# A change to a kernel

A Trainium2 kernel in raw Bass. Each change is traced through the code before it is run; then its result is given, and at the end why.

## The inputs

From the reference program:

~~~python
kernel_name = 'mk_vit_tower_postln_d2_tok_img768_r4_b79022'
~~~

The reference program's inputs, by name, type and shape:

~~~text
x: float32 [32, 3, 96, 96]
L0_tok_W: float32 [768, 192]
L0_tok_b: float32 [192]
L0_tok_positions: float32 [1, 192, 14, 14]
L0_tok_cls_embedding: float32 [1, 1, 192]
L0_attn_qkv_w: float32 [576, 192]
L0_attn_qkv_b: float32 [576]
L0_attn_ln_g: float32 [192]
L0_attn_ln_b: float32 [192]
L0_ffn_ln1_w: float32 [192]
L0_ffn_ln2_w: float32 [192]
L0_ffn_c_attn_w: float32 [576, 192]
L0_ffn_c_proj_w: float32 [192, 192]
L0_ffn_w_g: float32 [8, 192]
L0_ffn_c_fc: float32 [8, 192, 768]
L0_ffn_c_proj_e: float32 [8, 768, 192]
L1_attn_scale: float32 [12]
L1_attn_w_qkv: float32 [576, 192]
L1_attn_w_proj: float32 [192, 192]
L1_attn_b_proj: float32 [192]
L1_ffn_attn_q: float32 [4, 192, 768]
L1_ffn_attn_k: float32 [4, 192, 768]
L1_ffn_attn_v: float32 [4, 192, 768]
L1_ffn_attn_o: float32 [4, 768, 192]
L1_ffn_ffn_wi: float32 [4, 192, 768]
L1_ffn_ffn_wo: float32 [4, 768, 192]
L1_ffn_ln1: float32 [4, 192]
L1_ffn_ln2: float32 [4, 192]
L1_ffn_ln_f: float32 [192]
L1_ffn_rel_emb: float32 [32, 12]
L1_ffn_gate_w: float32 [2, 192, 8]
L1_ffn_moe_w1: float32 [2, 8, 192, 768]
L1_ffn_moe_w2: float32 [2, 8, 768, 192]
~~~

## The kernel

This version passes the check below. Parts that the changes do not touch are left out, as marked.

~~~python
from contextlib import ExitStack
import numpy as np
import concourse.bass as bass
from concourse import mybir
ALU = mybir.AluOpType
# ... lines 6 to 11 stand in the diff
B, CIN, IMGSZ, PATCH = 32, 3, 96, 16
GRID = IMGSZ // PATCH
NTOK = GRID * GRID + 1
C = 192
KC = C // 2
H = 12
IPG = 3
TG = IPG * NTOK
G = -(-B // IPG)
T = G * TG
T_REAL = B * NTOK
PD = CIN * PATCH * PATCH
PCH = PD // 128
F = 768
FC = F // 128
E = 8
TOP_K = 2
CAP = TOP_K * T_REAL // E
CAP += CAP % 2
LAYERS = 4
MOE_LAYERS = (1, 3)
NEG = -1.0e30
# ... lines 34 to 40 stand in the diff
class Att:
    def __init__(self, a):
        self.a = a
        self.t5 = a >= T5
        self.d = T5_D if self.t5 else SMALL_D
        self.rows = 64 if self.t5 else 32
        self.per_chunk = 128 // self.rows
        self.chunks = H // self.per_chunk
        self.items = self.chunks // 3
        self.proj = a != NEIGH
        self.pe_mask = not self.t5
        self.och = 128 if self.t5 else KC
# ... lines 53 to 60 left out
def stages():
    out = [("att", 0), ("att", 1), ("ffn", 0), ("att", 2)]
    for l in range(LAYERS):
        out += [("att", T5 + l), ("ffn", 1 + l)]
    return out
def ffn_runs(f):
    if f == 0:
        return list(range(E))
# ... lines 69 to 74 stand in the diff
        return [[("Q", g, j)] for j in range(s.items)] + [[("K", g, j)] for j in range(s.items)] + \
               [[("V", g, j)] for j in range(s.items)]
    out = []
# ... lines 78 to 86 left out
    for n in range(units + 3):
        g, u = divmod(n, 4)
        if u == 0:
# ... lines 90 to 99 left out
            if a in (NEIGH, DIAG) and g >= 3:
                fill.append([("N2", g - 3)])
            if g + 2 < G:
                fill.append([("A", g + 2)])
            count, given, gap = len(fill), 0, 0
# ... lines 105 to 110 stand in the diff
            steps.append([("PT", (n - 2) // 4, (n - 2) % 4)])
        if 3 <= n:
            steps.append([("PV", (n - 3) // 4, (n - 3) % 4)])
# ... lines 114 to 129 left out
    last = [G - 2, G - 1] if s.proj else []
    if s.proj and ("Y", G - 2) in out:
        last = [G - 1]
# ... lines 133 to 137 left out
def ffn_order(f):
    out = []
    runs = ffn_runs(f)
# ... lines 141 to 180 stand in the diff
                turned[key] = len(turned)
            if step[0] in ("TOK", "Y", "N2") or (st == ("att", NEIGH) and step[0] == "PV" and step[2] == 3) \
                    or (step[0] == "D" and step[1] == len(ffn_runs(st[1])) - 1):
# ... lines 184 to 198 stand in the diff
GAIN = {("att", 1): 0, ("ffn", 0): 1}
for _l in range(LAYERS):
    GAIN[("att", T5 + _l)] = 2 + 2 * _l
    GAIN[("ffn", 1 + _l)] = 3 + 2 * _l
NGAIN = 2 + 2 * LAYERS
WG = {0: 0, 2: 1, 4: 2}
QK_SMALL = 4 * 32 * 3
AWB_W = 4 * 2 * QK_SMALL + 2 * C
# ... lines 207 to 213 stand in the diff
            return ctx.enter_context(nc.sbuf_tensor(name, shape, dt))
        def ps(name, shape):
            return ctx.enter_context(nc.psum_tensor(name, shape, F32))
        def sem(name):
# ... lines 218 to 249 stand in the diff
        mv = sb("mv", [TG, NORM_RING, 2])
        var = sb("var", [TG, NORM_RING])
        rs = sb("rs", [TG, NORM_RING])
# ... lines 253 to 262 left out
        hot1 = sb("hot1", [TG, G, E])
        hot2 = sb("hot2", [TG, G, E])
        both = sb("both", [TG, G, E])
# ... lines 266 to 271 stand in the diff
        ps_pt = ps("ps_pt", [128, 512])
        ps_o = ps("ps_o", [128, 2, 512])
# ... lines 274 to 280 stand in the diff
        norm_done = sem("norm_done")
        pool_step = sem("pool_step")
        turn_full = sem("turn_full")
        xt_ready = sem("xt_ready")
        proj_full = sem("proj_full")
        proj_taken = [sem(f"proj_taken{i}") for i in range(2)]
        score_full = sem("score_full")
        score_taken = [sem(f"score_taken{i}") for i in range(2)]
        shifted = sem("shifted")
        prob_ready = sem("prob_ready")
        pt_full = sem("pt_full")
        pt_taken = sem("pt_taken")
        o_full = sem("o_full")
        o_ready = sem("o_ready")
        gap_ready = sem("gap_ready")
        egap_ready = sem("egap_ready")
        hot_ready = sem("hot_ready")
        gate_ready = sem("gate_ready")
        out_done = sem("out_done")
        dve_step = sem("dve_step")
        ident = const[:, K_IDENT:K_IDENT + TG]
        band = const[:, K_BAND:K_BAND + TG]
# ... lines 303 to 323 stand in the diff
                sp.dma_start(dst, src).then_inc(const_in, 16)
            def load_patch(g):
                if g >= PATCH_RING:
# ... lines 327 to 366 stand in the diff
            def proj_bank(key):
                n = PROJ[key]
                if n >= 2:
                    pe.wait_ge(proj_taken[n % 2], n // 2)
                return ps_proj[:, n % 2, :]
            def proj_out(key):
                n = PROJ[key]
                pe.wait_ge(proj_taken[n % 2], n // 2 + 1)
# ... lines 375 to 379 left out
            def turn(st, g):
                n = TURNED[(st, "A", g)]
                pe.wait_ge(norm_done, READY[(st, g)] + 1)
# ... lines 383 to 388 stand in the diff
                    for c in range(2):
                        last = pe.matmul(ps_turn[0:KC, (2 + c) * TG:(3 + c) * TG], src[:, g, c * KC:(c + 1) * KC],
                                         band, start=True, stop=True)
                last.then_inc(turn_full, 1)
            def att_step(st, step):
# ... lines 394 to 396 left out
                par = g % 2
# ... lines 398 to 400 left out
                elif kind == "TOK":
                    bank = proj_bank(key)
                    pe.wait_ge(patch_in[g % PATCH_RING], 16 * (g // PATCH_RING + 1))
# ... lines 404 to 406 left out
                    last.then_inc(proj_full, 1)
                elif kind in ("Q", "K"):
                    j = step[2]
                    bank = proj_bank(key)
                    pe.wait_ge(xt_ready, TURNED[(st, "A", g)] + 1)
# ... lines 412 to 427 stand in the diff
                                             stop=(n == len(terms) - 1))
                    last.then_inc(proj_full, 1)
                elif kind == "V":
                    j = step[2]
# ... lines 432 to 442 stand in the diff
                    u = step[2]
                    bank = score_bank(key)
                    if u == 0:
# ... lines 446 to 455 left out
                    last.then_inc(score_full, 1)
# ... lines 457 to 465 left out
                elif kind == "PV":
# ... lines 467 to 471 left out
                    for i, (c, p) in enumerate(s.heads(u)):
                        h = s.head(c, p)
                        at = (h % 6) * (s.d + 1)
                        last = pe.matmul(ps_o[0:TG, h // 6, at:at + s.d + 1], probt[:, u % 2, i, :], v[:, (a * G + g) % 3, h, :],
                                         start=True, stop=True, skip_group_check=True)
                    if u == 3:
                        last.then_inc(o_full, 1)
                elif kind == "OT":
# ... lines 480 to 483 left out
                    for i in range(n):
                        m = j * n + i
                        last = pe.transpose(bank[0:s.och, i * TG:(i + 1) * TG],
                                            o[:, par, m * s.och:(m + 1) * s.och], ident)
                    last.then_inc(proj_full, 1)
                elif kind == "Y":
                    bank = proj_bank(key)
# ... lines 491 to 501 stand in the diff
                f = st[1]
                kind = step[0]
                key = (st, *step)
                if kind == "A":
                    turn(st, step[1])
                elif kind == "L":
# ... lines 508 to 516 stand in the diff
                    pe.wait_ge(hot_ready, 1)
                    rhs = both[:].rearrange("p g e -> p (g e)")
                    pe.matmul(bank[0:TG, 0:G * E], before_m, rhs, start=True, stop=True)
                    pe.matmul(bank[0:TG, G * E:2 * G * E], ones_m, rhs, start=True, stop=True).then_inc(score_full, 1)
                elif kind == "U":
                    _, k, b, m = step
                    r = RUN0[f] + k
# ... lines 524 to 560 stand in the diff
                    (att_step if st[0] == "att" else ffn_step)(st, step)
        @block.scalar
        def _(act):
            def take_proj(key):
                n = PROJ[key]
                act.wait_ge(proj_full, n + 1)
                return ps_proj[:, n % 2, :], proj_taken[n % 2]
# ... lines 568 to 579 stand in the diff
                                              ps_turn[0:KC, 2 * TG:4 * TG].rearrange("p (c n) -> p c n", c=2), ACT.Copy)
                last.then_inc(xt_ready, 1)
            act.wait_ge(const_in, 16 * NCONST)
            act.wait_ge(setup_done, 1)
            gates = 0
            for st in stages():
                for step in order(st):
# ... lines 587 to 590 left out
                    elif kind in ("Q", "K"):
                        bank, taken = take_proj(key)
                        j = step[2]
                        dst = qt if kind == "Q" else kt
                        act.activation(dst[:, step[1] % 2, 3 * j:3 * j + 3, :],
                                       bank[:, 0:3 * TG].rearrange("p (c n) -> p c n", c=3), ACT.Copy).then_inc(taken, 1)
                    elif kind == "E":
                        _, g, u = step
                        a = st[1]
                        n = SCORE[(st, "S", g, u)]
                        if ATTS[a].t5:
                            act.wait_ge(shifted, unit(a - T5, g, u) + 1)
                        else:
                            act.wait_ge(score_taken[n % 2], n // 2 + 1)
                        act.activation(prob[:, unit(a, g, u) % 3, :, :], prob[:, unit(a, g, u) % 3, :, :], ACT.Exp).then_inc(prob_ready, 1)
                    elif kind == "PT":
                        _, g, u = step
                        act.wait_ge(pt_full, unit(st[1], g, u) + 1)
                        act.activation(probt[:, u % 2, :, :], ps_pt[0:TG, 0:3 * TG].rearrange("p (c n) -> p c n", c=3),
                                       ACT.Copy).then_inc(pt_taken, 1)
                    elif kind == "OT":
                        bank, taken = take_proj(key)
# ... lines 613 to 619 stand in the diff
                        gates += 1
                        act.wait_ge(gap_ready, gates)
                        act.activation(egap[:], gap[:], ACT.Exp).then_inc(egap_ready, 1)
# ... lines 623 to 632 stand in the diff
            def link(ins):
                steps[0] += 1
                ins.then_inc(pool_step, 1)
                pool.wait_ge(pool_step, steps[0])
            pool.wait_ge(const_in, 16 * NCONST)
            pool.wait_ge(setup_done, 1)
            for (st, kind, g), n in NORMS.items():
                m = n % NORM_RING
                v, r, t = var[:, m:m + 1], rs[:, m:m + 1], tmp[:, 0:1]
                pool.wait_ge(stats_ready, n + 1)
                for _ in range(3):
                    link(pool.tensor_tensor(t, r, r, ALU.mult))
# ... lines 645 to 651 stand in the diff
                    return pool.tensor_scalar(dst, src, r, None, ALU.mult)
                if kind == "TOK":
                    link(centred(xng, xg))
                    link(pool.tensor_tensor(xng, xng, row[:, R_LNG, :], ALU.mult))
# ... lines 656 to 668 left out
                elif st == ("att", CAUSAL):
                    last = centred(xng, xg)
                elif st == ("ffn", LAYERS):
                    link(scaled(xng, xg))
                    link(pool.tensor_tensor(xng, xng, row[:, R_LNF, :], ALU.mult))
# ... lines 674 to 679 stand in the diff
            steps = [0]
            def link(ins):
                steps[0] += 1
                ins.then_inc(dve_step, 1)
                dve.wait_ge(dve_step, steps[0])
            def tell(ins, which, value):
                ins.then_inc(which, 1)
                dve.wait_ge(which, value)
# ... lines 688 to 706 left out
            def take_proj(key):
                n = PROJ[key]
                dve.wait_ge(proj_full, n + 1)
                return ps_proj[:, n % 2, :], proj_taken[n % 2], n // 2 + 1
            def take_score(key):
                n = SCORE[key]
                dve.wait_ge(score_full, n + 1)
                return ps_score[:, n % 2, :], score_taken[n % 2], n // 2 + 1
            def softmax_shift(st, step, t5_units):
                a, (_, g, u) = st[1], step
                bank, taken, value = take_score((st, *step))
                scores = bank[0:TG, 0:3 * TG].rearrange("p (h k) -> p h k", h=3)
                dst = prob[:, unit(a, g, u) % 3, :, :]
# ... lines 720 to 723 left out
                ins = dve.tensor_tensor(dst, scores, negmax[:].unsqueeze(2).to_broadcast([TG, 3, TG]), ALU.add)
# ... lines 725 to 728 left out
            def divide(a, g):
                s = ATTS[a]
                dve.wait_ge(o_full, a * G + g + 1)
# ... lines 732 to 734 left out
                for b in range(2):
                    ins = dve.tensor_tensor(
# ... lines 737 to 742 left out
            dve.wait_ge(const_in, 16 * NCONST)
            link(dve.tensor_copy(identb[:], ident))
            for a, at in enumerate((K_BLOCK, K_CAUSAL, K_DIAG)):
                for i in range(3):
# ... lines 747 to 770 stand in the diff
                if st[0] == "att" and st[1] < T5:
                    scale_weights(st[1])
                for step in order(st):
                    kind = step[0]
                    key = (st, *step)
                    if kind == "TOK":
                        g = step[1]
                        bank, taken, value = take_proj(key)
# ... lines 779 to 789 stand in the diff
                        softmax_shift(st, step, 0)
                    elif kind == "PV" and step[2] == 3:
# ... lines 792 to 797 left out
                    elif kind == "Y":
                        g, a = step[1], st[1]
                        bank, taken, value = take_proj(key)
# ... lines 801 to 810 left out
                    elif kind == "N2":
                        g = step[1]
                        before = "PV" if st == ("att", NEIGH) else "Y" if st[0] == "att" else "D"
                        dve.wait_ge(norm_done, NORMS[(st, before, g)] + 1)
                        norm_slot((st, "N2", g))
                        rms = st == ("att", DIAG)
                        src = held[:, g, :] if st[0] == "ffn" else x[:, g, :]
                        start_norm((st, "N2", g), src, rms, RMS_EPS if rms else LN_EPS)
                    elif kind == "L":
                        g = step[1]
                        bank, taken, value = take_score(key)
# ... lines 822 to 831 left out
                    elif kind == "CNT":
                        bank, taken, value = take_score(key)
# ... lines 834 to 853 left out
                    elif kind == "D":
# ... lines 855 to 859 left out
                        if e < 0:
                            ins = dve.tensor_tensor(x[:, g, :], bank[0:TG, 0:C], x[:, g, :], ALU.add)
                        else:
                            ins = dve.scalar_tensor_tensor(out=x[:, g, :], in0=bank[0:TG, 0:C],
# ... lines 864 to 873 left out
def lay_out(inp):
# ... lines 875 to 879 left out
    patches = z.reshape(G, TG, PCH, 128).transpose(0, 3, 2, 1)
    def chunks(w, k):
        return w.reshape(-1, k, w.shape[-1]).transpose(1, 0, 2)
    def flat(w):
        return w.reshape(w.shape[0], -1)
    t = np.arange(TG)
    same = (t[:, None] // NTOK) == (t[None, :] // NTOK)
    const = np.zeros((TG, K_WIDTH), np.float32)
# ... lines 888 to 894 left out
    const[:, K_IOTA:] = np.tile(np.arange(E), G)
    edge = np.where((t % NTOK == 0) | (t % NTOK == NTOK - 1), 2.0, 3.0).astype(np.float32)[None]
    rows = np.zeros((TG, 6, C), np.float32)
# ... lines 898 to 904 left out
    for i in range(IPG):
        rows[i * NTOK, R_POS] = f["L0_tok_cls_embedding"][0, 0]
        rows[i * NTOK + 1:(i + 1) * NTOK, R_POS] = pos
        rows[i * NTOK + 1:(i + 1) * NTOK, R_TOKB] = f["L0_tok_b"]
    gains = np.zeros((NGAIN, C), np.float32)
# ... lines 910 to 917 stand in the diff
    n = np.abs(rel)
    me = nb // 2
    nf = np.maximum(n, 1).astype(np.float32)
    large = me + (np.log(nf / np.float32(me)) / np.float32(np.log(maxd / me)) * np.float32(nb - me)).astype(np.int32)
    buckets = (rel > 0) * nb + np.where(n < me, n, np.minimum(large, nb - 1))
    heads = [ATTS[T5].head(c, s) for u in range(4) for c, s in ATTS[T5].heads(u)]
    bias = np.zeros((TG, H, TG), np.float32)
# ... lines 925 to 937 left out
    aw_neigh = np.concatenate(
# ... lines 939 to 948 left out
    wo_t5 = np.stack([flat(chunks(f["L1_ffn_attn_o"][l], 128)) for l in range(LAYERS)])
    up, down = list(f["L0_ffn_c_fc"]), list(f["L0_ffn_c_proj_e"])
    for l in range(LAYERS):
        up.append(f["L1_ffn_ffn_wi"][l])
        down.append(f["L1_ffn_ffn_wo"][l])
# ... lines 954 to 969 stand in the diff
    out = nc.dram_tensor("out_dram", (T_REAL, C), F32, kind="ExternalOutput").ap()
    tower(nc, *args, out)
    r = run_bass_kernel_spmd(nc, [arrays], core_ids=[0])
    return r.results[0]["out_dram"].reshape(B, NTOK, C)
~~~

## The check

Each version is built for the chip and then run in the instruction-level simulator with its race detector on. The run must end, and the outputs must be finite and agree with the reference within bounds. A version can fail by a data race, a semaphore race, a deadlock, NaN or inf, wrong values, a read of memory that it has not written, or a refusal by the build. The simulator fills memory that was never written with NaN and refuses most reads of bytes that still belong to an earlier tile. The race detector takes semaphore waits and drains, with what follows from them, as order. Queue order serves between TensorE's matmuls and transposes, except in the row-tile case below; on another engine it does not order a compute instruction's write after an earlier compute instruction's read, whatever the distance. It also counts as data races, when nothing orders them, two engines on one PSUM bank and 32-partition quadrant, reads included; two matmuls from different row tiles of one tiling mode into one bank and quadrant; and two Pool instructions in which different Q7 cores both read or both write the same 16 partitions, the cores being counted from each operand's start partition. A wait on an engine's compute instruction covers its earlier compute instructions. Most reads of SBUF or PSUM bytes last written under another tensor's name are refused, padding included.

## Change 1, to the kernel above

~~~diff
--- before.py
+++ after.py
@@ -6,6 +6,7 @@
 ACT = mybir.ActivationFunctionType
 AX = mybir.AxisListType
 F32 = mybir.dt.float32
+F32R = mybir.dt.float32r
 BF16 = mybir.dt.bfloat16
 I32 = mybir.dt.int32
 U32 = mybir.dt.uint32
@@ -34,7 +35,11 @@
 LN_EPS, RMS_EPS = 1e-5, 1e-6
 SMALL_D = C // H
 T5_D = 64
-BLOCKS = [(0, 4), (4, 4), (8, 3)]
+BLOCKS = [(0, 3), (3, 3), (6, 3), (9, 2)]
+NB = len(BLOCKS)
+BLOCK_OF = [b for b, (g0, n) in enumerate(BLOCKS) for _ in range(n)]
+TP = TG + TG % 2
+CX = 2 * 128
 RSQRT_SEED = 1597463007.0
 NEIGH, CAUSAL, DIAG, T5 = 0, 1, 2, 3
 NATT = 3 + LAYERS
@@ -69,6 +74,11 @@
     return [-1] + (list(range(E)) if f - 1 in MOE_LAYERS else [])
 def is_moe(f):
     return f == 0 or f - 1 in MOE_LAYERS
+RUN0 = {0: 0}
+for _f in range(LAYERS):
+    RUN0[_f + 1] = RUN0[_f] + len(ffn_runs(_f))
+NRUNS = RUN0[LAYERS] + len(ffn_runs(LAYERS))
+FFN_AFTER = {CAUSAL: 0} | {T5 + l: 1 + l for l in range(LAYERS)}
 def att_order(a):
     s = ATTS[a]
     def qkv(g):
@@ -105,6 +115,8 @@
         steps = []
         if n < units:
             steps.append([("S", g, u)])
+        if n == 1 and a in FFN_AFTER:
+            out.append(("W", RUN0[FFN_AFTER[a]]))
         if 1 <= n <= units:
             steps.append([("E", (n - 1) // 4, (n - 1) % 4)])
         if 2 <= n < units + 2:
@@ -141,40 +153,47 @@
     before = []
     for k in range(len(runs)):
         for b, (g0, n) in enumerate(BLOCKS):
-            if k == 0 and not (f == 0 and b == 2):
+            if k == 0:
                 for g in range(g0, g0 + n):
                     out.append(("A", g))
                     if f == 0:
                         out.append(("L", g))
             if f == 0 and (k, b) == (0, 1):
                 out += [("U", k, b, m) for m in range(FC)]
-                for g in range(BLOCKS[2][0], G):
+                for g in range(g0 + n, G):
                     out += [("A", g), ("L", g)]
                 out += [("CNT",), ("GATE",)] + before
-                before = [("D", k, g) for g in range(g0, g0 + n)]
-                continue
-            for m in range(FC):
-                out.append(("U", k, b, m))
-                if m and before:
-                    out.append(before.pop(0))
+                before = []
+            else:
+                for m in range(FC):
+                    out.append(("U", k, b, m))
+                    if m and before:
+                        out.append(before.pop(0))
+                    if m == 0 and b == 1 and k + 1 < len(runs):
+                        out.append(("W", RUN0[f] + k + 1))
+            if f == 0 and (k, b) == (0, 1):
+                out.append(("W", RUN0[f] + 1))
             out += before
             before = [("D", k, g) for g in range(g0, g0 + n)]
-            if f and is_moe(f) and (k, b) == (0, 2):
+            if f and is_moe(f) and (k, b) == (0, NB - 1):
                 out += [("L", g) for g in range(G)] + [("GATE",)]
     out += before
     if f == LAYERS:
         out += [("N2", g) for g in range(G)]
-    return out
+    seen = set()
+    return [x for x in out if x not in seen and not seen.add(x)]
 def order(stage):
     return att_order(stage[1]) if stage[0] == "att" else ffn_order(stage[1])
 def numbered():
-    proj, score, turned, ready, norms = {}, {}, {}, {}, {}
+    proj, score, turned, ready, norms, hidden = {}, {}, {}, {}, {}, {}
     every = stages()
     for st, after in zip(every, every[1:] + [None]):
         for step in order(st):
             key = (st, *step)
             if step[0] in ("TOK", "Q", "K", "V", "OT", "Y", "U"):
                 proj[key] = len(proj)
+                if step[0] == "U":
+                    hidden[key] = len(hidden)
             elif step[0] in ("S", "L", "CNT", "D"):
                 score[key] = len(score)
             elif step[0] == "A":
@@ -184,15 +203,11 @@
                 g = step[2] if step[0] == "D" else step[1]
                 norms[(st, step[0], g)] = len(norms)
                 ready[(st if step[0] == "TOK" else after, g)] = len(norms) - 1
-    return proj, score, turned, ready, norms
-PROJ, SCORE, TURNED, READY, NORMS = numbered()
+    return proj, score, turned, ready, norms, hidden
+PROJ, SCORE, TURNED, READY, NORMS, HIDDEN = numbered()
 NORM_RING = 6
-RUN0 = {0: 0}
-for _f in range(LAYERS):
-    RUN0[_f + 1] = RUN0[_f] + len(ffn_runs(_f))
-NRUNS = RUN0[LAYERS] + len(ffn_runs(LAYERS))
 FW_RING = 2
-PATCH_RING = 3
+PATCH_RING = 2
 K_IDENT, K_BAND, K_BLOCK, K_CAUSAL, K_DIAG, K_BEFORE, K_ONES, K_IOTA = [TG * i for i in range(8)]
 K_WIDTH = 7 * TG + G * E
 R_LNG, R_LNB, R_BPROJ, R_LNF, R_POS, R_TOKB = range(6)
@@ -207,7 +222,7 @@
 AWC_W = 2 * 2 * QK_SMALL + 2 * C + 2 * C
 AWE_W = 3 * 2 * F
 WO_W = FC * C
-def tower(nc, patches, tok_w, consts, rows, gains, gates_w, head_scale, bias_src, edge,
+def tower(nc, patches, tok_w, consts, rows, gains, gains_ffn, gates_w, head_scale, bias_src, edge,
           aw_neigh, aw_causal, aw_diag, aw_t5, wo_t5, w1_all, w2_all, out):
     with ExitStack() as ctx:
         def sb(name, shape, dt=F32):
@@ -218,32 +233,35 @@
             return ctx.enter_context(nc.semaphore(name))
         x = sb("x", [TG, G, C])
         held = sb("held", [TG, G, C])
-        xn = sb("xn", [TG, G, C])
-        xt = sb("xt", [KC + 1, 2, T])
+        xn = sb("xn", [TG, G, CX])
+        xt = sb("xt", [KC + 1, 2, 2, TG])
+        xa_hi = sb("xa_hi", [128, G, TP], F32R)
+        xa_lo = sb("xa_lo", [128, G, TP], F32R)
+        xb = sb("xb", [128, G, TP], F32R)
         xband = sb("xband", [KC + 1, 2, 2, TG])
         patch = sb("patch", [128, PATCH_RING, PCH, TG])
         tokw = sb("tokw", [128, PCH, C])
         const = sb("const", [TG, K_WIDTH])
         row = sb("row", [TG, 6, C])
         gain = sb("gain", [KC, 2, NGAIN])
-        gatew = sb("gatew", [KC, 2, 3, E])
+        gainf = sb("gainf", [128, 2, 1 + LAYERS])
+        gatew = sb("gatew", [128, 2, 3, E])
+        gate_hi = sb("gate_hi", [128, 2, 3, E], F32R)
+        gate_lo = sb("gate_lo", [128, 2, 3, E], F32R)
         hscale = sb("hscale", [KC, QK_SMALL])
         identb = sb("identb", [TG, TG], BF16)
         maskb = sb("maskb", [TG, 3, 3, TG], BF16)
         relbias = sb("relbias", [TG, H, TG])
-        aw = sb("aw", [128, 2, AWE_W])
-        wo = sb("wo", [128, 2, WO_W])
-        w1 = sb("w1", [KC, FW_RING, 2 * F])
-        w2 = sb("w2", [128, FW_RING, FC * C])
-        qt = sb("qt", [128, 2, 6, TG])
-        kt = sb("kt", [128, 2, 6, TG])
-        v64 = sb("v64", [TG, 3, H, T5_D + 1])
+        aw_small = sb("aw_small", [KC + 1, AWB_W])
+        aw_big = sb("aw_big", [KC, AWE_W])
+        wo = sb("wo", [128, WO_W])
+        w1_in = sb("w1_in", [128, 2, F])
+        w2_in = sb("w2_in", [128, FC * C])
+        w1_hi = sb("w1_hi", [128, FW_RING, 2, F], F32R)
+        w1_lo = sb("w1_lo", [128, FW_RING, 2, F], F32R)
+        w2_hi = sb("w2_hi", [128, FW_RING, FC, C], F32R)
+        w2_lo = sb("w2_lo", [128, FW_RING, FC, C], F32R)
         v16 = sb("v16", [TG, 3, H, SMALL_D + 1])
-        prob = sb("prob", [TG, 3, 3, TG])
-        probt = sb("probt", [TG, 2, 3, TG])
-        o = sb("o", [TG, 2, F])
-        ot = sb("ot", [128, 2, 6, TG])
-        hid = sb("hid", [128, 2, FC, 4 * TG])
         negmax = sb("negmax", [TG, 3])
         rden = sb("rden", [TG, H])
         stat = sb("stat", [TG, 6])
@@ -266,6 +284,19 @@
         cnt = sb("cnt", [TG, 2, G, E])
         cw = sb("cw", [TG, G, E])
         onesr = sb("onesr", [1, 2])
+        with ExitStack() as att_only:
+            def sa(name, shape):
+                return att_only.enter_context(nc.sbuf_tensor(name, shape, F32))
+            qt = sa("qt", [128, 2, 6, TG])
+            kt = sa("kt", [128, 2, 6, TG])
+            v64 = sa("v64", [TG, 3, H, T5_D + 1])
+            prob = sa("prob", [TG, 3, 3, TG])
+            probt = sa("probt", [TG, 2, 3, TG])
+            o = sa("o", [TG, 2, F])
+            ot = sa("ot", [128, 6, TG])
+        hid_hi = sb("hid_hi", [128, 2, FC, 3 * TP], F32R)
+        hid_lo = sb("hid_lo", [128, 2, FC, 3 * TP], F32R)
+        hid = sb("hid", [128, 2, 3 * TP])
         ps_turn = ps("ps_turn", [128, 512])
         ps_proj = ps("ps_proj", [128, 2, 512])
         ps_score = ps("ps_score", [128, 2, 512])
@@ -274,7 +305,11 @@
         const_in = sem("const_in")
         patch_in = [sem(f"patch_in{i}") for i in range(PATCH_RING)]
         aw_in = [sem(f"aw_in{i}") for i in range(2)]
-        fw_in = [sem(f"fw_in{i}") for i in range(FW_RING)]
+        fw_in = sem("fw_in")
+        fw_hi = sem("fw_hi")
+        fw_ready = sem("fw_ready")
+        xhi_ready = sem("xhi_ready")
+        hid_ready = sem("hid_ready")
         setup_done = sem("setup_done")
         aw_scaled = sem("aw_scaled")
         stats_ready = sem("stats_ready")
@@ -303,21 +338,21 @@
         before_m = const[:, K_BEFORE:K_BEFORE + TG]
         ones_m = const[:, K_ONES:K_ONES + TG]
         iota = const[:, K_IOTA:K_IOTA + G * E].rearrange("p (g e) -> p g e", g=G)
-        def aw_part(slot, at, n):
-            return aw[:, slot, at:at + 2 * n].rearrange("p (c n) -> p c n", c=2)
-        def tokens(g, n=1):
-            return slice(g * TG, (g + n) * TG)
+        def aw_part(a, at, n):
+            w = aw_small if a in (NEIGH, DIAG) else aw_big
+            return w[:, at:at + 2 * n].rearrange("p (c n) -> p c n", c=2)
+        aw_uses = {NEIGH: 16, DIAG: 32, CAUSAL: 16} | {T5 + l: 16 + 32 * (l + 1) for l in range(LAYERS)}
         def v_of(a):
             return v64 if ATTS[a].t5 else v16
         def unit(a, g, u):
             return (a * G + g) * 4 + u
-        NCONST = 10
+        NCONST = 11
         def last_item(table, st):
             return max(n for key, n in table.items() if key[0] == st)
         block = ctx.enter_context(nc.Block())
         @block.sync
         def _(sp):
-            for dst, src in ((const[:], consts), (tokw[:], tok_w), (row[:], rows), (gain[:], gains),
+            for dst, src in ((const[:], consts), (tokw[:], tok_w), (row[:], rows), (gain[:], gains), (gainf[:], gains_ffn),
                              (gatew[:], gates_w), (hscale[:], head_scale), (relbias[:], bias_src),
                              (xband[KC:KC + 1, 0, 0, :], edge), (xband[KC:KC + 1, 1, 0, :], edge),
                              (onesr[:], consts[0:1, K_ONES:K_ONES + 2])):
@@ -327,40 +362,41 @@
                     sp.wait_ge(proj_full, PROJ[(("att", 0), "TOK", g - PATCH_RING)] + 1)
                 sp.dma_start(patch[:, g % PATCH_RING, :, :], patches[g]).then_inc(patch_in[g % PATCH_RING], 16)
             def load_aw(a):
-                if a >= 2:
-                    st = ("att", a - 2)
-                    sp.wait_ge(proj_full, last_item(PROJ, st) + 1)
+                before = {DIAG: NEIGH, T5: CAUSAL}.get(a, a - 1)
+                if a > CAUSAL:
+                    sp.wait_ge(proj_full, last_item(PROJ, ("att", before)) + 1)
+                    if a == DIAG:
+                        sp.wait_ge(o_full, (NEIGH + 1) * G)
                 src = (aw_neigh, aw_causal, aw_diag)[a] if a < T5 else aw_t5[a - T5]
-                sp.dma_start(aw[0:src.shape[0], a % 2, 0:src.shape[1]], src).then_inc(aw_in[a % 2], 16)
+                dst = aw_small if a in (NEIGH, DIAG) else aw_big
+                sp.dma_start(dst[0:src.shape[0], 0:src.shape[1]], src).then_inc(aw_in[a % 2 if a < T5 else 1], 16)
                 if a >= T5:
-                    sp.dma_start(wo[:, a % 2, :], wo_t5[a - T5]).then_inc(aw_in[a % 2], 16)
+                    sp.dma_start(wo[:], wo_t5[a - T5]).then_inc(aw_in[1], 16)
             def load_fw(r):
-                s = r % FW_RING
-                if r >= FW_RING:
-                    f = max(f for f in RUN0 if RUN0[f] <= r - FW_RING)
-                    k = r - FW_RING - RUN0[f]
-                    sp.wait_ge(score_full, SCORE[(("ffn", f), "D", k, G - 1)] + 1)
-                sp.dma_start(w1[:, s, :], w1_all[r]).then_inc(fw_in[s], 16)
-                sp.dma_start(w2[:, s, :], w2_all[r]).then_inc(fw_in[s], 16)
-            for g in range(PATCH_RING):
-                load_patch(g)
+                if r >= 1:
+                    sp.wait_ge(fw_ready, r)
+                sp.dma_start(w1_in[:].rearrange("p c n -> p (c n)"), w1_all[r]).then_inc(fw_in, 16)
+                sp.dma_start(w2_in[:], w2_all[r]).then_inc(fw_in, 16)
+            load_patch(0)
+            load_patch(1)
             load_aw(0)
             for g in range(PATCH_RING, G):
                 load_patch(g)
             load_aw(1)
-            for r in range(FW_RING):
-                load_fw(r)
+            load_fw(0)
             for st in stages():
-                if st[0] == "att" and st[1] + 2 < NATT:
-                    load_aw(st[1] + 2)
-                if st[0] == "ffn":
-                    for k in range(len(ffn_runs(st[1]))):
-                        if RUN0[st[1]] + k + FW_RING < NRUNS:
-                            load_fw(RUN0[st[1]] + k + FW_RING)
+                for step in order(st):
+                    if step[0] == "W" and step[1] + 1 < NRUNS:
+                        load_fw(step[1] + 1)
+                if st[0] == "att":
+                    a = st[1]
+                    after = {NEIGH: DIAG, CAUSAL: T5, DIAG: None}.get(a, a + 1)
+                    if after is not None and after < NATT:
+                        load_aw(after)
             for g in range(G):
                 n = min(TG, T_REAL - g * TG)
                 sp.wait_ge(norm_done, READY[(None, g)] + 1)
-                sp.dma_start(out[g * TG:g * TG + n, :], xn[0:n, g, :]).then_inc(out_done, 16)
+                sp.dma_start(out[g * TG:g * TG + n, :], xn[0:n, g, 0:C]).then_inc(out_done, 16)
             sp.wait_ge(out_done, 16 * G)
         @block.tensor
         def _(pe):
@@ -383,6 +419,11 @@
                 if n:
                     pe.wait_ge(xt_ready, n)
                 src = x if st == ("att", DIAG) else xn
+                if st[0] == "ffn":
+                    for c in range(2):
+                        last = pe.transpose(ps_turn[:, c * TP:c * TP + TG], src[:, g, c * 128:(c + 1) * 128], ident)
+                    last.then_inc(turn_full, 1)
+                    return
                 for c in range(2):
                     last = pe.transpose(ps_turn[0:KC, c * TG:(c + 1) * TG], src[:, g, c * KC:(c + 1) * KC], ident)
                 if st == ("att", NEIGH):
@@ -412,16 +453,16 @@
                     width = F if s.t5 else QK_SMALL
                     which = 0 if kind == "Q" else 1
                     if a == NEIGH:
-                        parts = [(aw_part(a % 2, (2 * which + i) * 2 * width, width), i) for i in range(2)]
+                        parts = [(aw_part(a, (2 * which + i) * 2 * width, width), i) for i in range(2)]
                     else:
-                        parts = [(aw_part(a % 2, which * 2 * width, width), 0)]
+                        parts = [(aw_part(a, which * 2 * width, width), 0)]
                     for i in range(3):
                         m = 3 * j + i
                         terms = []
                         for w, banded in parts:
                             for c in range(2):
                                 k = KC + 1 if a == NEIGH and c == 0 else KC
-                                src = xband[0:k, par, c, :] if banded else xt[0:k, c, tokens(g)]
+                                src = xband[0:k, par, c, :] if banded else xt[0:k, par, c, :]
                                 terms.append((w[0:k, c, m * 128:(m + 1) * 128], src))
                         for n, (w, src) in enumerate(terms):
                             last = pe.matmul(bank[:, i * TG:(i + 1) * TG], w, src, start=(n == 0),
@@ -432,11 +473,11 @@
                     bank = proj_bank(key)
                     width = F if s.t5 else C
                     at = (4 if s.t5 or a != NEIGH else 8) * (F if s.t5 else QK_SMALL)
-                    w = aw_part(a % 2, at, width)
+                    w = aw_part(a, at, width)
                     n = width // s.items
                     for c in range(2):
                         k = KC + 1 if a == NEIGH and c == 0 else KC
-                        last = pe.matmul(bank[0:TG, 0:n], xt[0:k, c, tokens(g)], w[0:k, c, j * n:(j + 1) * n],
+                        last = pe.matmul(bank[0:TG, 0:n], xt[0:k, par, c, :], w[0:k, c, j * n:(j + 1) * n],
                                          start=(c == 0), stop=(c == 1))
                     last.then_inc(proj_full, 1)
                 elif kind == "S":
@@ -491,11 +532,11 @@
                     for j in range(s.items):
                         proj_out((st, "OT", g, j))
                     if s.t5:
-                        w = wo[:, a % 2, :].rearrange("p (c n) -> p c n", c=FC)
+                        w = wo[:].rearrange("p (c n) -> p c n", c=FC)
                     else:
-                        w = aw_part(a % 2, 4 * QK_SMALL + 2 * C, C)
+                        w = aw_part(a, 4 * QK_SMALL + 2 * C, C)
                     for c in range(s.ochunks):
-                        last = pe.matmul(bank[0:TG, 0:C], ot[0:s.och, par, c, :], w[0:s.och, c, :],
+                        last = pe.matmul(bank[0:TG, 0:C], ot[0:s.och, c, :], w[0:s.och, c, :],
                                          start=(c == 0), stop=(c == s.ochunks - 1))
                     last.then_inc(proj_full, 1)
             def ffn_step(st, step):
@@ -508,9 +549,11 @@
                     g = step[1]
                     bank = score_bank(key)
                     pe.wait_ge(xt_ready, TURNED[(st, "A", g)] + 1)
-                    for c in range(2):
-                        last = pe.matmul(bank[0:TG, 0:E], xt[0:KC, c, tokens(g)], gatew[:, c, WG[f], :],
-                                         start=(c == 0), stop=(c == 1))
+                    terms = [(xa_hi, gate_hi, 0), (xa_hi, gate_lo, 0), (xa_lo, gate_hi, 0), (xb, gate_hi, 1),
+                             (xb, gate_lo, 1)]
+                    for i, (src, w, c) in enumerate(terms):
+                        last = pe.matmul(bank[0:TG, 0:E], src[:, g, 0:TG], w[:, c, WG[f], :], start=(i == 0),
+                                         stop=(i == len(terms) - 1))
                     last.then_inc(score_full, 1)
                 elif kind == "CNT":
                     bank = score_bank(key)
@@ -524,37 +567,36 @@
                     slot = r % FW_RING
                     bank = proj_bank(key)
                     if m == 0 and b == 0:
-                        pe.wait_ge(fw_in[slot], 32 * (r // FW_RING + 1))
+                        pe.wait_ge(fw_ready, r + 1)
                     g0, n = BLOCKS[b]
                     if m == 0 and k == 0:
                         pe.wait_ge(xt_ready, TURNED[(st, "A", g0 + n - 1)] + 1)
-                    w = w1[:, slot, :].rearrange("p (c n) -> p c n", c=2)
-                    for c in range(2):
-                        last = pe.matmul(bank[:, 0:n * TG], w[:, c, m * 128:(m + 1) * 128], xt[0:KC, c, tokens(g0, n)],
-                                         start=(c == 0), stop=(c == 1))
+                    terms = [(w1_hi, 0, xa_hi), (w1_hi, 0, xa_lo), (w1_lo, 0, xa_hi), (w1_hi, 1, xb), (w1_lo, 1, xb)]
+                    for i, (w, c, src) in enumerate(terms):
+                        last = pe.matmul(bank[:, 0:n * TP], w[:, slot, c, m * 128:(m + 1) * 128],
+                                         src[:, g0:g0 + n, :].rearrange("p g t -> p (g t)"), start=(i == 0),
+                                         stop=(i == len(terms) - 1))
                     last.then_inc(proj_full, 1)
                 elif kind == "D":
                     _, k, g = step
                     r = RUN0[f] + k
                     slot = r % FW_RING
                     bank = score_bank(key)
-                    b = min(g // 4, 2)
+                    b = BLOCK_OF[g]
                     if g == BLOCKS[b][0]:
-                        for m in range(FC - 2, FC):
-                            proj_out((st, "U", k, b, m))
-                    at = (g - BLOCKS[b][0]) * TG
-                    w = w2[:, slot, :].rearrange("p (c n) -> p c n", c=FC)
+                        pe.wait_ge(hid_ready, HIDDEN[(st, "U", k, b, FC - 1)] + 1)
+                    at = (g - BLOCKS[b][0]) * TP
                     for m in range(FC):
-                        last = pe.matmul(bank[0:TG, 0:C], hid[:, (3 * r + b) % 2, m, at:at + TG], w[:, m, :],
-                                         start=(m == 0), stop=(m == FC - 1))
+                        for i, (src, w) in enumerate(((hid_hi, w2_hi), (hid_hi, w2_lo), (hid_lo, w2_hi))):
+                            last = pe.matmul(bank[0:TG, 0:C], src[:, b % 2, m, at:at + TG], w[:, slot, m, :],
+                                             start=(m == 0 and i == 0), stop=(m == FC - 1 and i == 2))
                     last.then_inc(score_full, 1)
             pe.wait_ge(const_in, 16 * NCONST)
             pe.wait_ge(setup_done, 1)
             for st in stages():
                 if st[0] == "att":
                     a = st[1]
-                    uses = sum(32 if b >= T5 else 16 for b in range(a % 2, a + 1, 2))
-                    pe.wait_ge(aw_in[a % 2], uses)
+                    pe.wait_ge(aw_in[a % 2 if a < T5 else 1], aw_uses[a])
                     if a < T5:
                         pe.wait_ge(aw_scaled, a + 1)
                 for step in order(st):
@@ -568,12 +610,18 @@
             def turned(st, g):
                 n = TURNED[(st, "A", g)]
                 act.wait_ge(turn_full, n + 1)
+                if st[0] == "ffn":
+                    f = st[1]
+                    act.activation(xa_hi[:, g, 0:TG], ps_turn[:, 0:TG], ACT.Copy, scale=gainf[:, 0, f:f + 1])
+                    act.activation(xb[:, g, 0:TG], ps_turn[:, TP:TP + TG], ACT.Copy,
+                                   scale=gainf[:, 1, f:f + 1]).then_inc(xhi_ready, 1)
+                    return
                 if st in GAIN:
                     for c in range(2):
-                        last = act.activation(xt[0:KC, c, tokens(g)], ps_turn[0:KC, c * TG:(c + 1) * TG], ACT.Copy,
+                        last = act.activation(xt[0:KC, g % 2, c, :], ps_turn[0:KC, c * TG:(c + 1) * TG], ACT.Copy,
                                               scale=gain[:, c, GAIN[st]:GAIN[st] + 1])
                 else:
-                    last = act.activation(xt[0:KC, :, tokens(g)],
+                    last = act.activation(xt[0:KC, g % 2, :, :],
                                           ps_turn[0:KC, 0:2 * TG].rearrange("p (c n) -> p c n", c=2), ACT.Copy)
                     if st == ("att", NEIGH):
                         last = act.activation(xband[0:KC, g % 2, :, :],
@@ -613,7 +661,7 @@
                         _, g, j = step
                         s = ATTS[st[1]]
                         n = s.ochunks // s.items
-                        act.activation(ot[0:s.och, g % 2, j * n:(j + 1) * n, :],
+                        act.activation(ot[0:s.och, j * n:(j + 1) * n, :],
                                        bank[0:s.och, 0:n * TG].rearrange("p (c n) -> p c n", c=n),
                                        ACT.Copy).then_inc(taken, 1)
                     elif kind == "GATE":
@@ -623,10 +671,19 @@
                     elif kind == "U":
                         bank, taken = take_proj(key)
                         _, k, b, m = step
-                        r = RUN0[st[1]] + k
-                        n = BLOCKS[b][1] * TG
+                        n = BLOCKS[b][1] * TP
+                        h = HIDDEN[key]
                         func = ACT.Relu if ffn_runs(st[1])[k] < 0 else ACT.Gelu
-                        act.activation(hid[:, (3 * r + b) % 2, m, 0:n], bank[:, 0:n], func).then_inc(taken, 1)
+                        if h >= 2:
+                            act.wait_ge(hid_ready, h - 1)
+                        act.activation(hid[:, h % 2, 0:n], bank[:, 0:n], func)
+                        act.activation(hid_hi[:, b % 2, m, 0:n], bank[:, 0:n], func).then_inc(taken, 1)
+                    elif kind == "W":
+                        r = step[1]
+                        act.wait_ge(fw_in, 32 * (r + 1))
+                        act.activation(w1_hi[:, r % FW_RING, :, :], w1_in[:], ACT.Copy)
+                        act.activation(w2_hi[:, r % FW_RING, :, :].rearrange("p m c -> p (m c)"), w2_in[:],
+                                       ACT.Copy).then_inc(fw_hi, 1)
         @block.gpsimd
         def _(pool):
             steps = [0]
@@ -645,7 +702,7 @@
                     link(pool.tensor_tensor(t, t, v, ALU.mult))
                     link(pool.tensor_scalar(t, t, -0.5, 1.5, ALU.mult, ALU.add))
                     link(pool.tensor_tensor(r, r, t, ALU.mult))
-                mean, xg, xng = mv[:, m, 0:1], x[:, g, :], xn[:, g, :]
+                mean, xg, xng = mv[:, m, 0:1], x[:, g, :], xn[:, g, 0:C]
                 def centred(dst, src):
                     return pool.tensor_scalar(dst, src, mean, r, ALU.subtract, ALU.mult)
                 def scaled(dst, src):
@@ -674,6 +731,9 @@
                     last = pool.tensor_tensor(held[:, g, :], held[:, g, :], xng, ALU.add)
                 else:
                     last = scaled(xng, xg)
+                if kind == "Y" and st != ("att", DIAG):
+                    link(last)
+                    last = pool.tensor_copy(xn[:, g, C:CX], xn[:, g, 128:C])
                 last.then_inc(norm_done, 1)
         @block.vector
         def _(dve):
@@ -747,24 +807,31 @@
                     link(dve.tensor_copy(maskb[:, a, i, :], const[:, at:at + TG]))
             link(dve.tensor_tensor(relbias[:], relbias[:],
                                    const[:, K_BLOCK:K_BLOCK + TG].unsqueeze(1).to_broadcast([TG, H, TG]), ALU.add))
-            link(dve.memset(v64[:], 1.0))
             link(dve.memset(v16[:], 1.0))
-            link(dve.memset(xt[KC:KC + 1, 0, :], 1.0))
+            link(dve.memset(xt[KC:KC + 1, :, 0, :], 1.0))
+            for t in (xa_hi, xa_lo, xb):
+                link(dve.memset(t[:, :, TG:TP].bitcast(F32), 0.0))
+            link(dve.memset(w1_lo[64:128, :, 1, :].bitcast(F32), 0.0))
+            link(dve.memset(gate_lo[64:128, 1, :, :].bitcast(F32), 0.0))
+            link(dve.tensor_copy(gate_hi[:], gatew[:]))
+            link(dve.tensor_tensor(gate_lo[:, 0, :, :], gatew[:, 0, :, :], gate_hi[:, 0, :, :].bitcast(F32),
+                                   ALU.subtract))
+            link(dve.tensor_tensor(gate_lo[0:64, 1, :, :], gatew[0:64, 1, :, :], gate_hi[0:64, 1, :, :].bitcast(F32),
+                                   ALU.subtract))
             link(dve.tensor_tensor(row[:, R_POS, :], row[:, R_POS, :], row[:, R_TOKB, :], ALU.add))
             tell(dve.memset(rden[:], 0.0), setup_done, 1)
             def scale_weights(a):
-                dve.wait_ge(aw_in[a % 2], 16 * (a // 2 + 1))
+                dve.wait_ge(aw_in[a % 2], aw_uses[a])
                 n = 2 * QK_SMALL
-                k = KC + 1 if a == NEIGH else KC
                 if a == NEIGH:
                     s = float(SMALL_D) ** -0.5
-                    link(dve.tensor_scalar(aw[0:k, 0, 0:n], aw[0:k, 0, 0:n], 1.2 * s, None, ALU.mult))
-                    ins = dve.tensor_scalar(aw[0:k, 0, n:2 * n], aw[0:k, 0, n:2 * n], -0.2 * s, None, ALU.mult)
+                    link(dve.tensor_scalar(aw_small[:, 0:n], aw_small[:, 0:n], 1.2 * s, None, ALU.mult))
+                    ins = dve.tensor_scalar(aw_small[:, n:2 * n], aw_small[:, n:2 * n], -0.2 * s, None, ALU.mult)
                 elif a == CAUSAL:
-                    ins = dve.tensor_scalar(aw[0:k, 1, 0:n], aw[0:k, 1, 0:n], float(SMALL_D) ** -0.5, None, ALU.mult)
+                    ins = dve.tensor_scalar(aw_big[:, 0:n], aw_big[:, 0:n], float(SMALL_D) ** -0.5, None, ALU.mult)
                 else:
-                    w = aw_part(0, 0, QK_SMALL)[0:k]
-                    ins = dve.tensor_tensor(w, w, hscale[:].unsqueeze(1).to_broadcast([k, 2, QK_SMALL]), ALU.mult)
+                    w = aw_part(DIAG, 0, QK_SMALL)[0:KC]
+                    ins = dve.tensor_tensor(w, w, hscale[:].unsqueeze(1).to_broadcast([KC, 2, QK_SMALL]), ALU.mult)
                 tell(ins, aw_scaled, a + 1)
             gates = 0
             for st in stages():
@@ -779,11 +846,40 @@
                         tell(dve.tensor_tensor(x[:, g, :], bank[0:TG, 0:C], row[:, R_POS, :], ALU.add), taken, value)
                         norm_slot((st, "TOK", g))
                         start_norm((st, "TOK", g), x[:, g, :], False, LN_EPS)
+                    elif kind == "A" and st[0] == "ffn":
+                        g, f = step[1], st[1]
+                        n = TURNED[key]
+                        dve.wait_ge(xhi_ready, sum(1 for k, v in TURNED.items() if k[0][0] == "ffn" and v <= n))
+                        link(dve.scalar_tensor_tensor(
+                            out=xa_lo[:, g, 0:TG], in0=ps_turn[:, 0:TG], scalar=gainf[:, 0, f:f + 1],
+                            in1=xa_hi[:, g, 0:TG].bitcast(F32), op0=ALU.mult, op1=ALU.subtract))
+                        tell(dve.scalar_tensor_tensor(
+                            out=xb[64:128, g, 0:TG], in0=ps_turn[64:128, TP:TP + TG], scalar=gainf[64:128, 1, f:f + 1],
+                            in1=xb[64:128, g, 0:TG].bitcast(F32), op0=ALU.mult, op1=ALU.subtract), xt_ready, n + 1)
+                    elif kind == "W":
+                        r = step[1]
+                        dve.wait_ge(fw_hi, r + 1)
+                        slot = r % FW_RING
+                        link(dve.tensor_tensor(w1_lo[:, slot, 0, :], w1_in[:, 0, :],
+                                               w1_hi[:, slot, 0, :].bitcast(F32), ALU.subtract))
+                        link(dve.tensor_tensor(w1_lo[0:64, slot, 1, :], w1_in[0:64, 1, :],
+                                               w1_hi[0:64, slot, 1, :].bitcast(F32), ALU.subtract))
+                        tell(dve.tensor_tensor(w2_lo[:, slot, :, :].rearrange("p m c -> p (m c)"), w2_in[:],
+                                               w2_hi[:, slot, :, :].rearrange("p m c -> p (m c)").bitcast(F32),
+                                               ALU.subtract), fw_ready, r + 1)
+                    elif kind == "U":
+                        _, k, b, m = step
+                        n, h = BLOCKS[b][1] * TP, HIDDEN[key]
+                        dve.wait_ge(proj_taken[PROJ[key] % 2], PROJ[key] // 2 + 1)
+                        tell(dve.tensor_tensor(hid_lo[:, b % 2, m, 0:n], hid[:, h % 2, 0:n],
+                                               hid_hi[:, b % 2, m, 0:n].bitcast(F32), ALU.subtract), hid_ready, h + 1)
                     elif kind == "V":
                         _, g, j = step
                         bank, taken, value = take_proj(key)
                         s = ATTS[st[1]]
                         hs = H // s.items
+                        if s.t5:
+                            link(dve.memset(v64[:, (st[1] * G + g) % 3, j * hs:(j + 1) * hs, s.d:s.d + 1], 1.0))
                         tell(dve.tensor_copy(v_of(st[1])[:, (st[1] * G + g) % 3, j * hs:(j + 1) * hs, 0:s.d],
                                              bank[0:TG, 0:hs * s.d].rearrange("p (h d) -> p h d", h=hs)), taken, value)
                     elif kind == "S":
@@ -910,8 +1006,11 @@
     gains[0], gains[1] = f["L0_ffn_ln1_w"], f["L0_ffn_ln2_w"]
     gains[2::2], gains[3::2] = f["L1_ffn_ln1"], f["L1_ffn_ln2"]
     gains = gains.reshape(NGAIN, 2, KC).transpose(2, 1, 0)
-    gw = np.stack([f["L0_ffn_w_g"].T, f["L1_ffn_gate_w"][0], f["L1_ffn_gate_w"][1]])
-    gw = gw.reshape(3, 2, KC, E).transpose(2, 1, 0, 3)
+    def twice(w):
+        return np.stack([w[:128], np.concatenate([w[128:], w[128:]])], 1)
+    gains_ffn = twice(np.stack([f["L0_ffn_ln2_w"]] + list(f["L1_ffn_ln2"]), 1))
+    gw = np.stack([f["L0_ffn_w_g"].T, f["L1_ffn_gate_w"][0], f["L1_ffn_gate_w"][1]], 1)
+    gw = twice(gw.reshape(C, 3 * E)).reshape(128, 2, 3, E)
     hs = np.broadcast_to(np.repeat(f["L1_attn_scale"], 32)[None], (KC, QK_SMALL))
     rel = np.arange(NTOK)[None, :] - np.arange(NTOK)[:, None]
     nb, maxd = f["L1_ffn_rel_emb"].shape[0] // 2, 128
@@ -954,16 +1053,16 @@
         if l in MOE_LAYERS:
             up += list(f["L1_ffn_moe_w1"][MOE_LAYERS.index(l)])
             down += list(f["L1_ffn_moe_w2"][MOE_LAYERS.index(l)])
-    w1 = np.stack([flat(chunks(w, KC)) for w in up])
+    w1 = np.stack([flat(twice(w)) for w in up])
     w2 = np.stack([flat(chunks(w, 128)) for w in down])
-    out = [patches, chunks(f["L0_tok_W"], 128), const, rows, gains, gw, hs, bias, edge,
+    out = [patches, chunks(f["L0_tok_W"], 128), const, rows, gains, gains_ffn, gw, hs, bias, edge,
            aw_neigh, aw_causal, aw_diag, aw_t5, wo_t5, w1, w2]
     return [np.ascontiguousarray(a, dtype=np.float32) for a in out]
 def kernel(**inputs):
     import concourse.bacc as bacc
     from concourse.bass_utils import run_bass_kernel_spmd
     nc = bacc.Bacc("TRN2", target_bir_lowering=False, num_devices=1)
-    names = ["patches", "tok_w", "consts", "rows", "gains", "gates_w", "head_scale", "bias_src", "edge", "aw_neigh",
+    names = ["patches", "tok_w", "consts", "rows", "gains", "gains_ffn", "gates_w", "head_scale", "bias_src", "edge", "aw_neigh",
              "aw_causal", "aw_diag", "aw_t5", "wo_t5", "w1_all", "w2_all"]
     arrays = {n + "_dram": a for n, a in zip(names, lay_out(inputs))}
     args = [nc.dram_tensor(n, a.shape, F32, kind="ExternalInput").ap() for n, a in arrays.items()]
~~~

### Trace

1. Hunks in order.
- F32R dtype. BLOCKS becomes four blocks 3,3,3,2; TP=112, CX=256. RUN0 moves up, and FFN_AFTER is new.
- A `W` step enters att_order at n==1. ffn_order gets `W` steps and duplicate removal. HIDDEN numbers the U steps.
- PATCH_RING 3→2. `tower` gains the input gains_ffn.
- SBUF: xn widened, xt made a two-slot ring, new xa_hi/xa_lo/xb, gate_hi/lo, w1/w2 _in/_hi/_lo, aw_small/aw_big, one wo. Attention buffers sit in a closed ExitStack with hid_hi/hid_lo/hid allocated after it; ot has one slot.
- Semaphores: fw_in (single), fw_hi, fw_ready, xhi_ready, hid_ready.
- SP loads reordered. PE: 128-wide turn, five-term U and L, three-term D.
- ACT, DVE and Pool: splitting steps, and a Pool copy into xn columns 192:256.
- lay_out: `twice`.

2. Step lists. For f=0, (0,0) gives A,L 0..2 then six U. (0,1) gives A,L 3..5, six U, A,L 6..10, CNT, GATE, D(0,0..2), W(1). Do later blocks repeat A(6)? `seen` drops the repeats. `before` was emptied, so D(0,0..2) is not emitted twice. RUN0 is 0,8,9,18,19 and NRUNS is 28. W(0) sits in CAUSAL, W(8) in T5, W(9) in T5+1, and the rest inside the runs, in rising order.

3. Weight staging. `load_fw(r)` waits `fw_ready >= r`, which DVE's W(r-1) gives after waiting `fw_hi`. Both readers of w1_in/w2_in are therefore finished. `fw_in` is awaited at 32(r+1), and load r+1 is issued only after fw_ready r+1, so no later DMA can fill that count. r=0: 32. r=8: SP reaches it at W(7). r=27: issued at W(26), and the guard `< NRUNS` stops there.

4. Slot r%2 of w1_hi against PE reads of run r-2. W(r) follows U(r-1,b=1,m=0). ACT took that U after proj_full, and PE had D(r-2, 9..10) before it, at the latest at the end of block 0. Matmuls complete in program order, as the Trainium skill's tensor engine page says, so the slot is free. DVE's old reads of that slot precede fw_ready, which PE awaited. W(8) in T5 comes after run 6 by whole stages.

5. hid ring. ACT at h waits `hid_ready >= h-1`, so item h-2 is consumed and hid[h%2] is free. hid_hi[b%2,m] was last read by D of block b-2 (or 2 or 3 of the previous run), which PE issued before U(b,0). In f=0, D(0,0..2) precedes U(0,2,0). The transition from block 3 to block 0 also flips parity. PE's D waits for HIDDEN of m=5, plus one; DVE's lo write carries that increment after waiting proj_taken on ACT's second activation. Every wait points to an earlier step of the common order or to work that comes before it in the same step, so no cycle appears.

6. Overlaid bytes. ACT's first hid_hi write needs proj_full of a U, after all attention matmuls on PE. DVE's attention writes were awaited by PE or ACT before that. DVE's hid_lo write waits for ACT. In the other direction, ACT's Q waits proj_full after PE, which had waited hid_ready, so DVE is finished. Is anything read under a stale name? The v64 ones column was set only once; now `memset(v64[..., s.d:s.d+1], 1.0)` runs per V over six heads, with both items covering twelve. qt, kt, prob, probt, o and ot are rewritten by their steps. U writes 336 or 224 columns, and D reads at 0, 112, 224 for 111 columns. Nothing stale is read there.

7. Turn. PE writes ps_turn columns 0..110 and 112..222 from xn[0:128] and xn[128:256]. Who writes 192:256? Pool's tensor_copy for Y outside DIAG, linked after the source write; CAUSAL and every T5 are followed by an ffn. ACT reads the bank twice, DVE waits `xhi_ready`, reads, then raises xt_ready to n+1; PE waits xt_ready n before rewriting. No two engines share the bank at once. xt_ready has two incrementing engines, but each increment passes through PE's wait, so they are serial.

8. Arithmetic. xb is hi in rows 0..63 and value minus hi in rows 64..127; the in-place STT is elementwise. w1_hi chunk 1 carries the weights twice; w1_lo chunk 1 is lo over zeros. The five terms give hi·hi, lo·hi and hi·lo on all 192 features. Only lo·lo is dropped. The gate uses the same scheme with gate_lo rows 64.. zeroed. gainf is [128,2,5], indexed by f: ln2_w, then ln2 of each layer. These match the old gains.

9. Operand forms. U moves 336 or 224 columns, D 192, L 8, all even and within a bank. Padding columns TG:TP are zeroed before setup_done. DVE takes ps_turn from PSUM and one tensor from SBUF; starts 0 and 64 agree across operands. The Trainium skill does not say how float32r operands must be produced; the zero memsets go through bitcast(F32), which stays a small risk.

10. aw loads. The DIAG load waits for the end of NEIGH's proj and o_full; T5 waits CAUSAL's last Y. Sem 0 counts 16, 32; sem 1 counts 16, 48, 80, 112, 144, equal to aw_uses. CAUSAL needs 2304 columns of 4608. NCONST: eleven DMAs are listed.

11. xt with two slots uses the index xband already had, under the same A, Q and K steps. In the printed loop A(g+2) is in the fill of g; ACT writes only after PE's turn, so QKV(g) must be earlier. qkv's placement is left out, but xband depends on that of Q and K equally in NEIGH. Patch ring: load g waits TOK g-2, with patch_in at 16(g//2+1); load_aw(0) precedes patch 2.

12. ot without `g % 2`: does Y(g) read before OT(g+1) overwrites? ACT writes after PE's OT(g+1) transposes, so this holds if Y(g) precedes them in PE order. The OT and Y fill lines are left out; nothing printed contradicts it.

13. Space. Printed buffers before the overlay: x and held 16896, xn 11264, xt and xband 3552, xa/xb 14784, patch 5328, tokw 4608, const 3460, row 4608, gains 120, gates 576, hscale 1536, masks 2220, relbias 5328, aw 32256, wo 4608, w_in 10752, w1 24576, w2 18432, v16 2448, making 167352. Small printed ones are about 2300. Attention overlay 35484, hid overlay 34944. The peak is about 205136 of about 212,800. Unseen lines 253-262 have about 7.7 KB, and their neighbours take at most 704 each.

14. Weighing. No certain fault was found. The riskiest new access is hid_hi written over attention bytes, closed by ACT's wait on proj_full for U. What remains open is the unseen OT/Y order and float32r build rules. The forecast is a pass.

Verdict before the run: it passes the check (chance of passing: 79 in 100).

### Result

The version passed the check.

## Why change 1 passed

A near version read memory that it had not written, or went out of bounds:

~~~text
RuntimeError: Attempt to read data for sbuf tensor v16 (id: 46) accessed memory that's potentially conflicting with
  - ot (line 266, 
~~~

From that version to this one (the hunks that bear on the fault; one other is left out):

~~~diff
--- before.py
+++ after.py
@@ -262,17 +262,4 @@
         w2_hi = sb("w2_hi", [128, FW_RING, FC, C], F32R)
         w2_lo = sb("w2_lo", [128, FW_RING, FC, C], F32R)
-        with ExitStack() as att_only:
-            def sa(name, shape):
-                return att_only.enter_context(nc.sbuf_tensor(name, shape, F32))
-            qt = sa("qt", [128, 2, 6, TG])
-            kt = sa("kt", [128, 2, 6, TG])
-            v64 = sa("v64", [TG, 3, H, T5_D + 1])
-            prob = sa("prob", [TG, 3, 3, TG])
-            probt = sa("probt", [TG, 2, 3, TG])
-            o = sa("o", [TG, 2, F])
-            ot = sa("ot", [128, 2, 6, TG])
-        hid_hi = sb("hid_hi", [128, 2, FC, 3 * TP], F32R)
-        hid_lo = sb("hid_lo", [128, 2, FC, 3 * TP], F32R)
-        hid = sb("hid", [128, 2, 3 * TP])
         v16 = sb("v16", [TG, 3, H, SMALL_D + 1])
         negmax = sb("negmax", [TG, 3])
@@ -298,4 +285,17 @@
         cw = sb("cw", [TG, G, E])
         onesr = sb("onesr", [1, 2])
+        with ExitStack() as att_only:
+            def sa(name, shape):
+                return att_only.enter_context(nc.sbuf_tensor(name, shape, F32))
+            qt = sa("qt", [128, 2, 6, TG])
+            kt = sa("kt", [128, 2, 6, TG])
+            v64 = sa("v64", [TG, 3, H, T5_D + 1])
+            prob = sa("prob", [TG, 3, 3, TG])
+            probt = sa("probt", [TG, 2, 3, TG])
+            o = sa("o", [TG, 2, F])
+            ot = sa("ot", [128, 6, TG])
+        hid_hi = sb("hid_hi", [128, 2, FC, 3 * TP], F32R)
+        hid_lo = sb("hid_lo", [128, 2, FC, 3 * TP], F32R)
+        hid = sb("hid", [128, 2, 3 * TP])
         ps_turn = ps("ps_turn", [128, 512])
         ps_proj = ps("ps_proj", [128, 2, 512])
@@ -539,5 +537,5 @@
                         w = aw_part(a, 4 * QK_SMALL + 2 * C, C)
                     for c in range(s.ochunks):
-                        last = pe.matmul(bank[0:TG, 0:C], ot[0:s.och, par, c, :], w[0:s.och, c, :],
+                        last = pe.matmul(bank[0:TG, 0:C], ot[0:s.och, c, :], w[0:s.och, c, :],
                                          start=(c == 0), stop=(c == s.ochunks - 1))
                     last.then_inc(proj_full, 1)
@@ -664,5 +662,5 @@
                         s = ATTS[st[1]]
                         n = s.ochunks // s.items
-                        act.activation(ot[0:s.och, g % 2, j * n:(j + 1) * n, :],
+                        act.activation(ot[0:s.och, j * n:(j + 1) * n, :],
                                        bank[0:s.och, 0:n * TG].rearrange("p (c n) -> p c n", c=n),
                                        ACT.Copy).then_inc(taken, 1)
~~~

The riskiest point is the overlay. `with ExitStack() as att_only:` closes before `hid_hi`, `hid_lo` and `hid` are allocated, so they reuse the attention bytes. Per partition and without allocator padding, the attention group takes 35484 bytes and the hidden group 34944, so the last 540 bytes of `ot` lie past `hid`. Any SBUF tensor allocated next would share them. Here only `ps(...)` calls follow `hid = sb("hid", [128, 2, 3 * TP])`, so nothing else is placed there.

In the near version `ot` had two slots, making the group 38148 bytes, and `v16 = sb("v16", ...)` came right after `hid`. Without allocator padding, `v16` covered offsets 34944 to 37392, inside `ot` at 32820 to 38148. The message names exactly `v16` and `ot`. The one-slot `ot` alone would still overlap `v16`, though only in chunks that no small attention writes; the move to the end removes the overlap altogether.

`v16` gets its ones column once, from `link(dve.memset(v16[:], 1.0))`, and PV reads it in later small attentions, likely after `ot` was written. The hidden buffers may share attention bytes because the two groups are live in alternating stages and are rewritten before each use.

The rule comes from the check: most reads of bytes last written under another tensor's name are refused. The allocation order comes from the code and the message.

The trace in hindsight. The forecast was right. Step 6 decided it in part: it closed the handover and rewriting of the attention and hidden buffers, including the `v64` ones column. It did not ask which long-lived tensor follows the shorter group. Step 13 printed both totals, 35484 and 34944, without drawing the tail.

Step 2 is false in "W(8) in T5, W(9) in T5+1, and the rest inside the runs": `FFN_AFTER` also puts W(18) in T5+2 and W(19) in T5+3. The rising order still holds.

The sums in step 13 recount correctly. Steps 11, 12 and part of 13 rested on left-out lines. The pass settles, for the check, step 9's float32r doubt, step 12's OT/Y order and the space; the chip was not run.

To carry over. When a closed allocation scope lets a second group reuse bytes, add up both groups and list every tensor allocated afterwards: if the first group is longer, a long-lived tensor placed next shares its tail.
